# A change to a kernel

A Trainium2 kernel in Tile. Each change is traced through the code before it is run; then its result is given, and at the end why.

## The inputs

From the reference program:

~~~python
kernel_name = 'mk_conv_preact_d2_conv_nhwc96_29db72'
~~~

The reference program's inputs, by name, type and shape:

~~~text
x: float32 [1, 64, 64, 96]
L0_conv_in_proj_w: float32 [96, 384]
L0_conv_conv_w: float32 [192, 1, 3, 3]
L0_conv_conv_b: float32 [192]
L0_conv_x_proj_w: float32 [192, 38]
L0_conv_dt_proj_w: float32 [6, 192]
L0_conv_dt_proj_b: float32 [192]
L0_conv_A_log: float32 [192, 16]
L0_conv_D_skip: float32 [192]
L0_conv_out_proj_w: float32 [192, 96]
L0_conv_ln_g: float32 [192]
L0_conv_ln_b: float32 [192]
L1_conv_W_in: float32 [384, 96]
L1_conv_conv_w: float32 [192, 3]
L1_conv_conv_b: float32 [192]
L1_conv_W_x: float32 [38, 192]
L1_conv_W_dt: float32 [192, 6]
L1_conv_b_dt: float32 [192]
L1_conv_A_log: float32 [192, 16]
L1_conv_D: float32 [192]
L1_conv_W_out: float32 [96, 192]
~~~

## The kernel

This version passes the check below. Parts that the changes do not touch are left out, as marked.

~~~python
from contextlib import ExitStack
import numpy as np
import concourse.bass as bass
import concourse.tile as tile
from concourse import mybir
from concourse._compat import with_exitstack
from concourse.masks import make_identity
F32 = mybir.dt.float32
AF = mybir.ActivationFunctionType
ALU = mybir.AluOpType
PSUM = bass.MemoryType.PSUM
DRAM = bass.MemoryType.DRAM
H = W = 64
L = H * W
C = 96
DI = 192
NS = 16
R = 6
E = R + 2 * NS
P = 128
HALF = DI - P
GRP = 3
NB = 512
NCH = L // NB
CH = 1024
NSC = L // CH
GN_EPS = 1e-5
LN_EPS = 1e-5
UNITS = ([(n,) for n in range(NS)], [(n, n + NS // 2) for n in range(NS // 2)])
A_COL = (0, NS)
CB, DTB, DSK, LNG, LNB, ALOG = 0, 2, 4, 6, 8, 10
NVEC = ALOG + NS + NS // 2
def _log1p_coefficients(degree=9):
    cheb, poly = np.polynomial.chebyshev, np.polynomial.polynomial
    nodes = np.cos((np.arange(degree + 1) + 0.5) * np.pi / (degree + 1))
    at = (nodes + 1) / 2
    in_x = cheb.cheb2poly(cheb.chebfit(nodes, np.log1p(at) / at, degree))
    out = np.zeros(1)
    for a in in_x[::-1]:
        out = poly.polyadd(poly.polymul(out, [-1.0, 2.0]), [a])
    return [float(a) for a in out]
LOG1P = _log1p_coefficients()
WCLASS = ((0, 1, 160), (1, 2, 80), (2, 4, 56), (4, 16, 32))
DIRS = 4
WT = 192
WIN = WCLASS[0][2]
GONE = -105.0
def _log1p_quadratics(degree=8):
    cheb, poly = np.polynomial.chebyshev, np.polynomial.polynomial
    nodes = np.cos((np.arange(degree + 1) + 0.5) * np.pi / (degree + 1))
    at = (nodes + 1) / 2
    in_x = cheb.cheb2poly(cheb.chebfit(nodes, np.log1p(at) / at, degree))
    p = np.zeros(1)
    for a in in_x[::-1]:
        p = poly.polyadd(poly.polymul(p, [-1.0, 2.0]), [a])
    roots = [z for z in poly.polyroots(p) if z.imag > 0]
    assert len(roots) == degree // 2
    return float(p[-1]), [(-float(z.real), float(z.imag) ** 2) for z in roots]
LOG1P_S, LOG1P_Q = _log1p_quadratics()
def free(ap, *dims, at=0):
    return bass.AP(ap.tensor, ap.offset + at, [list(ap.ap[0]), *(list(d) for d in dims)])
def window_classes(t):
    found, at = [], 0
    for lo, hi, steps in WCLASS:
        hi = min(hi, NS // (1 + t))
        found.append((lo, hi - lo, steps, at))
        at += (hi - lo) * DIRS * steps
    return found, at
def reverse(ap):
    part, (step, n) = ap.ap
    return bass.AP(ap.tensor, ap.offset + (n - 1) * step, [list(part), [-step, n]])
def group_norm_scale(nc, sb, ps, grp, stats, name):
    mv = sb.tile([C, 2], F32, name=f"mv_{name}")
    nc.vector.bn_aggr(mv, stats)
    mean, dev, rstd = (sb.tile([C, 1], F32, name=f"{x}_{name}") for x in ("mean", "dev", "rstd"))
    p0 = ps.tile([C, 1], F32, tag="gn", name=f"gn0_{name}")
    nc.tensor.matmul(p0, grp, mv[:, 0:1], start=True, stop=True)
    nc.vector.tensor_scalar(mean, p0, 1.0 / GRP, None, ALU.mult)
    nc.vector.tensor_sub(dev, mv[:, 0:1], mean)
    nc.vector.scalar_tensor_tensor(dev, dev, dev, mv[:, 1:2], ALU.mult, ALU.add)
    p1 = ps.tile([C, 1], F32, tag="gn", name=f"gn1_{name}")
    nc.tensor.matmul(p1, grp, dev, start=True, stop=True)
    nc.vector.tensor_scalar(rstd, p1, 1.0 / GRP, GN_EPS, ALU.mult, ALU.add)
    nc.scalar.activation(rstd, rstd, AF.Sqrt)
    nc.vector.reciprocal(rstd, rstd)
    return mean, rstd
def load_layer(nc, sb, vec, w_z, w_x, dt_w, w_out, name):
    lay = {}
    lay["vec"] = sb.tile([P, NVEC], F32, name=f"vec_{name}")
    nc.sync.dma_start(lay["vec"], vec)
    lay["A"] = sb.tile([P, NVEC - ALOG], F32, name=f"A_{name}")
    nc.scalar.activation(lay["A"], lay["vec"][:, ALOG:], AF.Exp)
    nc.vector.tensor_scalar(lay["A"], lay["A"], -1.0, None, ALU.mult)
    lay["w_z"] = sb.tile([C, 2, P], F32, name=f"wz_{name}")
    nc.scalar.dma_start(lay["w_z"], w_z)
    lay["dt_w"] = sb.tile([R, 2, P], F32, name=f"dtw_{name}")
    nc.scalar.dma_start(lay["dt_w"], dt_w)
    for key, src, n in (("w_x", w_x, E), ("w_out", w_out, C)):
        lay[key] = [
            sb.tile([P, n], F32, name=f"{key}0_{name}"),
            sb.tile([HALF, n], F32, name=f"{key}1_{name}"),
        ]
        nc.sync.dma_start(lay[key][0], src[0:P])
        nc.sync.dma_start(lay[key][1], src[P:DI])
    return lay
def over_inner(nc, out, w, rhs0, rhs1):
    nc.tensor.matmul(out, w[0], rhs0, start=True, stop=False)
    nc.tensor.matmul(out, w[1], rhs1, start=False, stop=True)
def conv_in(nc, lay, u, sb, ps, w_in, conv_w, taps, shifted, dbl, name):
    wi = sb.tile([C, 2 * P], F32, name=f"wi_{name}")
    nc.sync.dma_start(wi, w_in)
    cw = sb.tile([C, taps, 2 * P], F32, name=f"cw_{name}")
    nc.scalar.dma_start(
        cw.rearrange("p k d -> p (k d)"),
        conv_w.rearrange("o k d -> o (k d)").to_broadcast([C, taps * 2 * P]),
    )
    for k in range(taps):
        nc.vector.tensor_mul(cw[:, k, :], cw[:, k, :], wi)
    for c in range(NCH):
        col = bass.ts(c, NB)
        for t in range(2):
            pc = ps.tile([P, NB], F32, tag="conv", bufs=3, name=f"pc_{name}_{c}_{t}")
            for k in range(taps):
                nc.tensor.matmul(
                    pc, cw[:, k, t * P : (t + 1) * P], shifted(c, k),
                    start=(k == 0), stop=(k == taps - 1),
                )
            nc.scalar.activation(
                u[:, t, col], pc, AF.Silu, bias=lay["vec"][:, CB + t : CB + t + 1]
            )
        pd = ps.tile([E, NB], F32, tag="dbl", bufs=2, name=f"pd_{name}_{c}")
        over_inner(nc, pd, lay["w_x"], u[:, 0, col], u[0:HALF, 1, col])
        nc.vector.tensor_copy(dbl[:, col], pd)
def make_dt(nc, tc, lay, t, dt, dbl_dram, name):
    bias = lay["vec"][:, DTB + t : DTB + t + 1]
    with tc.tile_pool(name=f"dt_{name}", bufs=2) as sb, tc.tile_pool(
        name=f"dtp_{name}", bufs=2, space=PSUM
    ) as ps:
        for c in range(NCH):
            col = bass.ts(c, NB)
            low = sb.tile([R, NB], F32, tag="low", name=f"low_{name}_{c}")
            nc.sync.dma_start(low, dbl_dram[0:R, col])
            pv = ps.tile([P, NB], F32, tag="pv", name=f"pv_{name}_{c}")
            nc.tensor.matmul(pv, lay["dt_w"][:, t, :], low, start=True, stop=True)
            e = sb.tile([P, NB], F32, tag="e", name=f"e_{name}_{c}")
            nc.scalar.activation(e, pv, AF.Abs, bias=bias)
            nc.scalar.activation(e, e, AF.Exp, scale=-1.0)
            nc.vector.tensor_scalar(dt[:, col], pv, bias, 0.0, ALU.add, ALU.max)
            p = sb.tile([P, NB], F32, tag="p", name=f"p_{name}_{c}")
            nc.vector.tensor_scalar(p, e, LOG1P[-1], None, ALU.mult)
            for a in LOG1P[-2::-1]:
                nc.vector.scalar_tensor_tensor(p, p, a, e, ALU.add, ALU.mult)
            nc.vector.tensor_add(dt[:, col], dt[:, col], p)
def load_states(nc, out, dbl_dram, first, states, c):
    share = P // len(states)
    for i, n in enumerate(states):
        row = dbl_dram[first + n : first + n + 1, bass.ts(c, CH)]
        nc.sync.dma_start(out[i * share : (i + 1) * share, :], row.to_broadcast([share, CH]))
def scan_tile(nc, lay, t, dt, w, gates, dbl_dram, fold, gate_bias, y, pools, name):
    units = UNITS[t]
    for ui, states in enumerate(units):
        a = lay["A"][:, A_COL[t] + ui : A_COL[t] + ui + 1]
        tag = f"{name}_{ui}"
        b, cc, da = [], [], []
        for c in range(NSC):
            b.append(pools["B"].tile([P, CH], F32, tag="B", name=f"B_{tag}_{c}"))
            load_states(nc, b[c], dbl_dram, R, states, c)
            cc.append(pools["C"].tile([P, CH], F32, tag="C", name=f"C_{tag}_{c}"))
            load_states(nc, cc[c], dbl_dram, R + NS, states, c)
            da.append(pools["dA"].tile([P, CH], F32, tag="dA", name=f"dA_{tag}_{c}"))
            nc.scalar.activation(da[c], dt[:, bass.ts(c, CH)], AF.Exp, scale=a)
        for gi, (backward, cum) in enumerate(gates):
            start = ui == 0 and gi == 0
            stop = ui == len(units) - 1 and gi == len(gates) - 1
            carry = 0.0
            for c in range(NSC)[:: -1 if backward else 1]:
                col = bass.ts(c, CH)
                if gi == 0:
                    nc.vector.tensor_mul(b[c], b[c], w[:, col])
                if cum is None:
                    f, into = b[c], b[c]
                else:
                    into = pools["g"].tile([P, CH], F32, tag="g", name=f"g_{tag}_{gi}_{c}")
                    nc.scalar.activation(into, cum[:, col], AF.Sigmoid, scale=a, bias=gate_bias)
                    nc.vector.tensor_mul(into, into, b[c])
                    f = into
                h = pools["h"].tile([P, CH], F32, tag="h", name=f"h_{tag}_{gi}_{c}")
                if backward:
                    nc.vector.tensor_tensor_scan(
                        reverse(h), reverse(da[c]), reverse(f), carry, ALU.mult, ALU.add
                    )
                    carry = h[:, 0:1]
                else:
                    nc.vector.tensor_tensor_scan(h, da[c], f, carry, ALU.mult, ALU.add)
                    carry = h[:, CH - 1 : CH]
                nc.vector.tensor_mul(into, h, cc[c])
                for k in range(CH // NB):
                    nc.tensor.matmul(
                        y[:, c * CH + k * NB : c * CH + (k + 1) * NB],
                        fold[t], into[:, bass.ts(k, NB)], start=start, stop=stop,
                    )
def layer0_front(nc, tc, out, keep, k, x, xT_dram, name):
    pad = out.tile([C, H + 2, W + 2], F32, name=f"pad{name}")
    nc.gpsimd.memset(pad, 0.0)
    norm = keep.tile([C, 2], F32, name=f"norm0{name}")
    with tc.tile_pool(name=f"front{name}", bufs=1) as sb, tc.tile_pool(
        name=f"frontp{name}", bufs=1, space=PSUM
    ) as ps:
        xt = sb.tile([P, L // P, C], F32, name=f"xt{name}")
# ... lines 210 to 216 left out
        xT = sb.tile([C, L], F32, name=f"xT{name}")
        stats = sb.tile([C, NCH, nc.vector.BN_STATS_DIM], F32, name=f"stats0{name}")
        for c in range(NCH):
            pt = ps.tile([C, NB], F32, tag="tr", bufs=2, name=f"pt{name}_{c}")
            for j in range(NB // P):
                nc.tensor.transpose(pt[:, bass.ts(j, P)], xt[:, c * (NB // P) + j, :], k["ident"])
# ... lines 223 to 226 left out
        rows = NB // W
# ... lines 228 to 236 left out
def tap_weights(nc, sb, w_in, conv_w, taps, name):
    wi = sb.tile([C, 2 * P], F32, name=f"wi_{name}")
    nc.sync.dma_start(wi, w_in)
    cw = sb.tile([C, taps, 2 * P], F32, name=f"cw_{name}")
    nc.scalar.dma_start(
        cw.rearrange("p k d -> p (k d)"),
        conv_w.rearrange("o k d -> o (k d)").to_broadcast([C, taps * 2 * P]),
    )
    for j in range(taps):
        nc.vector.tensor_mul(cw[:, j, :], cw[:, j, :], wi)
    return cw
def softplus(nc, sb, dt, pv, bias, k, shape, name):
    e, acc, q = (sb.tile([P, *shape], F32, tag=f"sp{n}", name=f"sp{n}_{name}") for n in "eaq")
    nc.scalar.activation(e, pv, AF.Abs, bias=bias)
    nc.scalar.activation(e, e, AF.Exp, scale=-1.0)
    nc.scalar.activation(dt, pv, AF.Relu, bias=bias)
    of = e
    for i, (_, b) in enumerate(LOG1P_Q):
        if i:
            q = sb.tile([P, *shape], F32, tag="spq", name=f"spq_{name}_{i}")
        nc.scalar.activation(q, e, AF.Square, bias=k["quad"][:, i : i + 1])
        nc.vector.scalar_tensor_tensor(acc, q, b, of, ALU.add, ALU.mult)
        of = acc
    nc.vector.scalar_tensor_tensor(dt, acc, LOG1P_S, dt, ALU.mult, ALU.add)
def windows(nc, tc, k, lay, uw, keep, dram, flag):
    dblw_dram = dram.tile([E, DIRS, WT], F32, name="dblw_dram")
    classes = [window_classes(t) for t in range(2)]
    n_col = classes[0][1]
    rows_dram = dram.tile([2, 2, n_col], F32, name="rows_dram")
    with tc.tile_pool(name="win", bufs=1) as sb, tc.tile_pool(
        name="winp", bufs=1, space=PSUM
    ) as ps:
        dblw = sb.tile([E, DIRS, WT], F32, name="dblw")
        for h in range(2):
            pd = ps.tile([E, 2, WT], F32, tag="wp", bufs=2, name=f"pdw_{h}")
# ... lines 272 to 289 left out
        for t in range(2):
            found, n_col = classes[t]
            flat = {}
            for part, key in enumerate("BC"):
                flat[key] = sb.tile([P, n_col], F32, name=f"w{key}_{t}")
# ... lines 295 to 300 left out
            dt = sb.tile([P, DIRS, WIN], F32, name=f"wdt_{t}")
            bias = lay["vec"][:, DTB + t : DTB + t + 1]
            for h in range(2):
                two = slice(2 * h, 2 * h + 2)
                pv = ps.tile([P, 2, WIN], F32, tag="wp", bufs=2, name=f"pvw_{t}_{h}")
# ... lines 306 to 309 left out
            w = sb.tile([P, DIRS, WIN], F32, name=f"ww_{t}")
            nc.vector.tensor_mul(w, dt, uw[:, t, :, 0:WIN])
            cum = sb.tile([P, DIRS, WIN], F32, name=f"wcum_{t}")
# ... lines 313 to 316 left out
            da, g = (sb.tile([P, n_col], F32, tag=f"w{n}", name=f"w{n}_{t}") for n in ("da", "g"))
            ends = sb.tile([P, NS // (1 + t), DIRS], F32, name=f"ends_{t}")
# ... lines 319 to 344 left out
            nc.vector.tensor_mul(g, g, flat["B"])
            h = flat["B"]
            nc.vector.tensor_tensor_scan(h, da, g, 0.0, ALU.mult, ALU.add)
            nc.vector.tensor_mul(g, h, flat["C"])
            y = keep.tile([P, DIRS, WT], F32, name=f"wy_{t}")
            nc.gpsimd.memset(y, 0.0)
            for ci, (first, n, steps, at) in enumerate(found):
# ... lines 352 to 355 left out
                total = sb.tile([P, DIRS, steps], F32, name=f"wsum_{t}_{ci}")
# ... lines 357 to 362 left out
            if t == 1:
                both = y
                y = keep.tile([P, DIRS, WT], F32, name="wy_both")
                for h in range(2):
                    py = ps.tile([P, 2, WT], F32, tag="wp", bufs=2, name=f"pyw_{h}")
# ... lines 368 to 372 left out
            worst = sb.tile([P, 1], F32, name=f"worst_{t}")
# ... lines 374 to 379 left out
        pf = ps.tile([1, P], F32, tag="wp", bufs=2, name="pflag")
        nc.tensor.transpose(pf, worst, k["ident"])
        most = sb.tile([1, 1], F32, name="most")
        nc.vector.tensor_reduce(most, pf, mybir.AxisListType.X, ALU.max)
        nc.vector.tensor_scalar(flag, most, GONE, None, ALU.is_gt)
    return ys
def add_windows(nc, v, ys):
    for t, y in enumerate(ys):
        at = t * L
# ... lines 389 to 398 left out
def layer0_short(nc, tc, k, lay, x, w_in, conv_w, v, xT_dram, dram, keep, flag):
    with tc.tile_pool(name="a", bufs=1) as sb, tc.tile_pool(name="ap", bufs=1, space=PSUM) as ps:
        pad, norm = layer0_front(nc, tc, sb, keep, k, x, xT_dram, "")
        cw = tap_weights(nc, sb, w_in, conv_w, 9, "0")
        uw = sb.tile([P, 2, DIRS, WT], F32, name="uw")
        rows, side = NB // W, WT // H
        for t in range(2):
            bias = lay["vec"][:, CB + t : CB + t + 1]
            pe = ps.tile([P, 2, H, side], F32, tag="conv", bufs=3, name=f"pe_{t}")
            for j in range(9):
                nc.tensor.matmul(
                    pe, cw[:, j, t * P : (t + 1) * P],
                    free(pad, (W - side, 2), (W + 2, H), (1, side), at=j // 3 * (W + 2) + j % 3),
                    start=(j == 0), stop=(j == 8),
                )
            for d in (2, 3):
                s = -1 if d == 3 else 1
                at = 2 * H * side - 1 if d == 3 else 0
                nc.scalar.activation(
                    uw[:, t, d, :].rearrange("p (w h) -> p w h", h=H),
                    free(pe, (s, side), (s * side, H), at=at), AF.Silu, bias=bias,
                )
        for c in (0, NCH - 1, *range(1, NCH - 1)):
            col = bass.ts(c, NB)
            for t in range(2):
                pc = ps.tile([P, NB], F32, tag="conv", bufs=3, name=f"pc_0_{c}_{t}")
                for j in range(9):
                    nc.tensor.matmul(
                        pc, cw[:, j, t * P : (t + 1) * P],
                        pad[:, c * rows + j // 3 : (c + 1) * rows + j // 3, j % 3 : j % 3 + W],
                        start=(j == 0), stop=(j == 8),
                    )
                u = sb.tile([P, NB], F32, tag="u", bufs=3, name=f"u_0_{c}_{t}")
                nc.scalar.activation(u, pc, AF.Silu, bias=lay["vec"][:, CB + t : CB + t + 1])
                if c == 0:
                    nc.gpsimd.tensor_copy(uw[:, t, 0, :], u[:, 0:WT])
                if c == NCH - 1:
                    nc.gpsimd.tensor_copy(uw[:, t, 1, :], reverse(u[:, NB - WT : NB]))
                nc.vector.tensor_scalar(v[:, t, col], u, k["d4"][:, t : t + 1], None, ALU.mult)
            if c == NCH - 1:
                ys = windows(nc, tc, k, lay, uw, sb, dram, flag)
        add_windows(nc, v, ys)
    return norm
def layer0_general(nc, tc, k, lay, x, w_in, conv_w, u, xT_dram, dram, keep):
    dbl_rows = dram.tile([E, L], F32, name="dbl_rows")
    dbl_cols = dram.tile([E, L], F32, name="dbl_cols")
    with tc.tile_pool(name="a", bufs=1) as sb, tc.tile_pool(name="ap", bufs=1, space=PSUM) as ps:
        pad, norm = layer0_front(nc, tc, sb, keep, k, x, xT_dram, "g")
        rows = NB // W
        dbl = sb.tile([E, L], F32, name="dbl0")
# ... lines 449 to 452 left out
        )
        nc.sync.dma_start(dbl_rows, dbl)
        dblc = sb.tile([E, L], F32, name="dblc")
        nc.vector.tensor_copy(
            dblc.rearrange("p (w h) -> p w h", h=H), dbl.rearrange("p (h w) -> p w h", w=W)
        )
        nc.scalar.dma_start(dbl_cols, dblc)
    for t in range(2):
        with tc.tile_pool(name=f"seq{t}", bufs=5) as seq:
            def seq_tile(name):
                return seq.tile([P, L], F32, tag="seq", name=f"{name}_{t}")
            def cumulate(dt, name):
                cf, cb = seq_tile(f"cf{name}"), seq_tile(f"cb{name}")
                one = k["ones"][:, 0:1].to_broadcast([P, L])
                nc.vector.tensor_tensor_scan(cf, one, dt, 0.0, ALU.mult, ALU.add)
                nc.vector.tensor_tensor_scan(
                    reverse(cb), one, reverse(dt), 0.0, ALU.mult, ALU.add
                )
                return [(False, cf), (True, cb)]
            dt = seq_tile("dt")
            make_dt(nc, tc, lay, t, dt, dbl_rows, f"g0_{t}")
            w = seq_tile("w")
            nc.vector.tensor_mul(w, dt, u[:, t, :])
            gates = cumulate(dt, "r")
            with ExitStack() as st:
                pools = {
                    k: st.enter_context(tc.tile_pool(name=f"{k}_{t}", bufs=n))
                    for k, n in (("B", 4), ("C", 4), ("dA", 4), ("g", 2), ("h", 2))
                }
                yp = st.enter_context(tc.tile_pool(name=f"y_{t}", bufs=1, space=PSUM))
                y = yp.tile([P, L], F32, tag="y", name=f"yr_{t}")
                scan_tile(nc, lay, t, dt, w, gates, dbl_rows, k["fold"], k["gate_bias"], y, pools, f"r{t}")
                dtc, wc = seq_tile("dtc"), seq_tile("wc")
                for to, of in ((dtc, dt), (wc, w)):
                    nc.scalar.copy(
                        to.rearrange("p (w h) -> p w h", h=H), of.rearrange("p (h w) -> p w h", w=W)
                    )
                for c in range(NCH):
                    col = bass.ts(c, NB)
                    nc.vector.scalar_tensor_tensor(
                        u[:, t, col], u[:, t, col], k["d4"][:, t : t + 1], y[:, col], ALU.mult, ALU.add
                    )
                gates = cumulate(dtc, "c")
                y = yp.tile([P, L], F32, tag="y", name=f"yc_{t}")
                scan_tile(nc, lay, t, dtc, wc, gates, dbl_cols, k["fold"], k["gate_bias"], y, pools, f"c{t}")
                for c in range(NCH):
                    nw = NB // H
                    view = u[:, t, :].rearrange("p (h w) -> p w h", w=W)[:, bass.ts(c, nw), :]
                    nc.vector.tensor_add(
                        view, view, y[:, bass.ts(c, NB)].rearrange("p (w h) -> p w h", h=H)
                    )
    return norm
def layer0_out(nc, tc, k, lay, u, mean0, rstd0, xT_dram, x1, stats):
    with tc.tile_pool(name="e", bufs=2) as sb, tc.tile_pool(name="ep", bufs=2, space=PSUM) as ps:
        gsc = [lay["vec"][:, LNG + t : LNG + t + 1] for t in range(2)]
        bsc = [lay["vec"][:, LNB + t : LNB + t + 1] for t in range(2)]
        mones = k["mones"]
        for c in range(NCH):
            col = bass.ts(c, NB)
            pm = ps.tile([P, NB], F32, tag="pm", name=f"pm_{c}")
            over_inner(nc, pm, mones, u[:, 0, col], u[0:HALF, 1, col])
            sq = sb.tile([P, 2, NB], F32, tag="sq", name=f"sq_{c}")
            for t in range(2):
                nc.vector.tensor_sub(u[:, t, col], u[:, t, col], pm)
                nc.scalar.activation(sq[:, t, :], u[:, t, col], AF.Square)
            pq = ps.tile([P, NB], F32, tag="pq", name=f"pq_{c}")
            over_inner(nc, pq, mones, sq[:, 0, :], sq[0:HALF, 1, :])
            sd = sb.tile([P, NB], F32, tag="sd", name=f"sd_{c}")
            nc.scalar.activation(sd, pq, AF.Sqrt, bias=k["ln_eps"])
            nc.vector.reciprocal(sd, sd)
            for t in range(2):
                nc.vector.scalar_tensor_tensor(
                    u[:, t, col], u[:, t, col], gsc[t], sd, ALU.mult, ALU.mult
                )
        for c in range(NCH):
            col = bass.ts(c, NB)
            xc = sb.tile([C, NB], F32, tag="xc", name=f"xc_{c}")
            nc.sync.dma_start(xc, xT_dram[:, col])
            xn = sb.tile([C, NB], F32, tag="xn", name=f"xn_{c}")
            nc.vector.tensor_scalar(xn, xc, mean0, rstd0, ALU.subtract, ALU.mult)
            for t in range(2):
                pz = ps.tile([P, NB], F32, tag="pz", name=f"pz0_{c}_{t}")
                nc.tensor.matmul(pz, lay["w_z"][:, t, :], xn, start=True, stop=True)
                sz = sb.tile([P, NB], F32, tag="sz", name=f"sz0_{c}_{t}")
                nc.scalar.activation(sz, pz, AF.Silu)
                nc.vector.scalar_tensor_tensor(
                    u[:, t, col], u[:, t, col], bsc[t], sz, ALU.add, ALU.mult
                )
            po = ps.tile([C, NB], F32, tag="po", name=f"po0_{c}")
            over_inner(nc, po, lay["w_out"], u[:, 0, col], u[0:HALF, 1, col])
            nc.vector.tensor_add(x1[:, col], po, xc)
            nc.vector.bn_stats(stats[:, c, :], x1[:, col])
def layer1(nc, tc, k, lay, w_in, conv_w, u, x1, pad1, stats, dbl_1, out):
    with tc.tile_pool(name="f", bufs=1) as sb, tc.tile_pool(name="fp", bufs=1, space=PSUM) as ps:
        mean1, rstd1 = group_norm_scale(nc, sb, ps, k["grp"], stats, "1")
        nc.gpsimd.memset(pad1[:, 0:2], 0.0)
        for c in range(NCH):
            nc.vector.tensor_scalar(
                pad1[:, 2 + c * NB : 2 + (c + 1) * NB], x1[:, bass.ts(c, NB)],
                mean1, rstd1, ALU.subtract, ALU.mult,
            )
        dbl = sb.tile([E, L], F32, name="dbl1")
        conv_in(
            nc, lay, u, sb, ps, w_in, conv_w, 3,
            lambda c, k: pad1[:, c * NB + k : (c + 1) * NB + k], dbl, "1",
        )
        nc.sync.dma_start(dbl_1, dbl)
    for t in range(2):
        with tc.tile_pool(name=f"seq1{t}", bufs=1) as seq:
            dt = seq.tile([P, L], F32, name=f"dt1_{t}")
            make_dt(nc, tc, lay, t, dt, dbl_1, f"1_{t}")
            w = seq.tile([P, L], F32, name=f"w1_{t}")
            nc.vector.tensor_mul(w, dt, u[:, t, :])
            with ExitStack() as st:
                pools = {
                    k: st.enter_context(tc.tile_pool(name=f"{k}1_{t}", bufs=n))
                    for k, n in (("B", 6), ("C", 6), ("dA", 6), ("h", 3))
                }
                yp = st.enter_context(tc.tile_pool(name=f"y1_{t}", bufs=1, space=PSUM))
                y = yp.tile([P, L], F32, tag="y", name=f"y1_{t}")
                scan_tile(
                    nc, lay, t, dt, w, [(False, None)], dbl_1, k["fold"], None, y, pools, f"s{t}"
                )
                for c in range(NCH):
                    col = bass.ts(c, NB)
                    nc.vector.scalar_tensor_tensor(
                        u[:, t, col], u[:, t, col], lay["vec"][:, DSK + t : DSK + t + 1],
                        y[:, col], ALU.mult, ALU.add,
                    )
    with tc.tile_pool(name="g", bufs=2) as sb, tc.tile_pool(name="gp", bufs=2, space=PSUM) as ps:
        for c in range(NCH):
            col = bass.ts(c, NB)
            for t in range(2):
                pz = ps.tile([P, NB], F32, tag="pz", name=f"pz1_{c}_{t}")
                nc.tensor.matmul(
                    pz, lay["w_z"][:, t, :], pad1[:, 2 + c * NB : 2 + (c + 1) * NB],
                    start=True, stop=True,
                )
                sz = sb.tile([P, NB], F32, tag="sz", name=f"sz1_{c}_{t}")
                nc.scalar.activation(sz, pz, AF.Silu)
                nc.vector.tensor_mul(u[:, t, col], u[:, t, col], sz)
            po = ps.tile([P, NB // P, C], F32, tag="po", name=f"po1_{c}")
            for j in range(NB // P):
                tok = slice(c * NB + j * P, c * NB + (j + 1) * P)
                for i, (lhsT, rhs) in enumerate((
                    (u[:, 0, tok], lay["w_out"][0]),
                    (u[0:HALF, 1, tok], lay["w_out"][1]),
                    (x1[:, tok], k["ident"][0:C, 0:C]),
                )):
                    nc.tensor.matmul(po[:, j, :], lhsT, rhs, start=(i == 0), stop=(i == 2))
            ob = sb.tile([P, NB // P, C], F32, tag="ob", name=f"ob_{c}")
            nc.scalar.copy(ob, po)
            nc.sync.dma_start(out[col].rearrange("(k p) d -> p k d", p=P), ob)
@with_exitstack
def tile_kernel(
    ctx: ExitStack, tc: tile.TileContext, x, w_in0, w_z0, cw0, w_x0, dt_w0, w_out0, vec0,
    w_in1, w_z1, cw1, w_x1, dt_w1, w_out1, vec1, out,
):
    nc = tc.nc
    const = ctx.enter_context(tc.tile_pool(name="const", bufs=1))
    dram = ctx.enter_context(tc.tile_pool(name="dram", bufs=1, space=DRAM))
    k = {}
    k["ident"] = ident = const.tile([P, P], F32, name="ident")
    make_identity(nc, ident)
    both = const.tile([P, P], F32, name="both")
    nc.vector.tensor_copy(both, ident)
    nc.vector.tensor_add(both[:, 0:HALF], both[:, 0:HALF], ident[:, HALF:P])
    nc.vector.tensor_copy(both[:, HALF:P], both[:, 0:HALF])
    k["fold"] = (ident, both)
    k["grp"] = grp = const.tile([C, C], F32, name="grp")
    nc.gpsimd.memset(grp, 1.0)
    for sign, base in ((1, 0), (-1, GRP - 1)):
        nc.gpsimd.affine_select(
            out=grp, in_=grp, compare_op=ALU.is_ge, fill=0.0, base=base,
            pattern=[[-GRP * sign, C // GRP], [0, GRP]], channel_multiplier=sign,
        )
    k["ones"] = const.tile([P, P], F32, name="ones")
    nc.gpsimd.memset(k["ones"], 1.0)
    mones = const.tile([P, P], F32, name="mones")
    nc.gpsimd.memset(mones, 1.0 / DI)
    k["mones"] = (mones, mones[0:HALF, :])
    k["gate_bias"] = const.tile([P, 1], F32, name="gate_bias")
    nc.gpsimd.memset(k["gate_bias"], -float(np.log(np.float64(np.float32(1e-12)))))
    k["ln_eps"] = const.tile([P, 1], F32, name="ln_eps")
    nc.gpsimd.memset(k["ln_eps"], LN_EPS)
    k["quad"] = const.tile([P, len(LOG1P_Q)], F32, name="quad")
    for i, (a, _) in enumerate(LOG1P_Q):
        nc.gpsimd.memset(k["quad"][:, i : i + 1], a)
    k["within"] = const.tile([P, DIRS, WIN], F32, name="within")
    nc.gpsimd.memset(k["within"], 1.0)
    nc.gpsimd.memset(k["within"][:, :, 0:1], 0.0)
    lay0 = load_layer(nc, const, vec0, w_z0, w_x0, dt_w0, w_out0, "0")
    lay1 = load_layer(nc, const, vec1, w_z1, w_x1, dt_w1, w_out1, "1")
    k["d4"] = const.tile([P, 2], F32, name="d4")
    nc.vector.tensor_scalar(k["d4"], lay0["vec"][:, DSK : DSK + 2], 4.0, None, ALU.mult)
    xT_dram = dram.tile([C, L], F32, name="xT_dram")
    dbl_1 = dram.tile([E, L], F32, name="dbl_1")
    flag = const.tile([1, 1], mybir.dt.int32, name="flag")
    flag_dram = dram.tile([1, 1], mybir.dt.int32, name="flag_dram")
    def run(general):
        g = "g" if general else ""
        with tc.tile_pool(name=f"res{g}", bufs=1) as res:
            u = res.tile([P, 2, L], F32, name=f"u{g}")
            if general:
                norm = layer0_general(
                    nc, tc, k, lay0, x, w_in0, cw0, u, xT_dram, dram, res
                )
            else:
                norm = layer0_short(
                    nc, tc, k, lay0, x, w_in0, cw0, u, xT_dram, dram, res, flag
                )
                nc.sync.dma_start(flag_dram, flag)
            with tc.tile_pool(name=f"one{g}", bufs=1) as one:
                x1 = one.tile([C, L], F32, name=f"x1{g}")
                pad1 = one.tile([C, L + 2], F32, name=f"pad1{g}")
                stats = one.tile([C, NCH, nc.vector.BN_STATS_DIM], F32, name=f"stats1{g}")
                layer0_out(nc, tc, k, lay0, u, *norm, xT_dram, x1, stats)
                layer1(nc, tc, k, lay1, w_in1, cw1, u, x1, pad1, stats, dbl_1, out)
    run(False)
    open_gates = nc.values_load(flag_dram, min_val=0, max_val=1)
    with tc.If(open_gates > 0):
        run(True)
def _tiles(a):
    return np.concatenate([a[..., :P], a[..., P:], a[..., P:]], axis=-1)
def _vectors(conv_b, dt_b, d, g, b, a_log):
    columns = [_tiles(v).reshape(2, P).T for v in (conv_b, dt_b, d, g, b)]
    low, high = a_log[P:, : NS // 2], a_log[P:, NS // 2 :]
    return np.concatenate([*columns, a_log[:P], np.concatenate([low, high])], axis=1)
def kernel(**inputs):
    import concourse.bacc as _bacc
    from concourse.bass_utils import run_bass_kernel_spmd as _run
    i = {k: np.asarray(v) for k, v in inputs.items()}
    l0 = {k[len("L0_conv_") :]: v for k, v in i.items() if k.startswith("L0_conv_")}
    l1 = {k[len("L1_conv_") :]: v for k, v in i.items() if k.startswith("L1_conv_")}
    w_in1 = l1["W_in"].T
    none = l1["D"]
    arrays = {
        "x": i["x"].reshape(L, C),
        "w_in0": _tiles(l0["in_proj_w"][:, :DI]),
        "w_z0": _tiles(l0["in_proj_w"][:, DI:]).reshape(C, 2, P),
        "cw0": _tiles(l0["conv_w"].reshape(DI, 9).T)[None],
        "w_x0": l0["x_proj_w"],
        "dt_w0": _tiles(l0["dt_proj_w"]).reshape(R, 2, P),
# ... lines 696 to 699 left out
        "w_in1": _tiles(w_in1[:, :DI]),
        "w_z1": _tiles(w_in1[:, DI:]).reshape(C, 2, P),
        "cw1": _tiles(l1["conv_w"].T)[None],
        "w_x1": l1["W_x"].T,
        "dt_w1": _tiles(l1["W_dt"].T).reshape(R, 2, P),
# ... lines 705 to 709 left out
    args = [
        nc.dram_tensor(f"in_{k}", v.shape, mybir.dt.from_np(v.dtype), kind="ExternalInput").ap()
        for k, v in arrays.items()
    ]
    args.append(nc.dram_tensor("out_0", (L, C), F32, kind="ExternalOutput").ap())
# ... lines 715 to 719 left out
~~~

## The check

Each version is built for the chip and then run in the instruction-level simulator with its race detector on. The run must end, and the outputs must be finite and agree with the reference within bounds. A version can fail by a data race, a semaphore race, a deadlock, NaN or inf, wrong values, a read of memory that it has not written, or a refusal by the build. The simulator fills memory that was never written with NaN and refuses most reads of bytes that still belong to an earlier tile. Tile gives a tile its slot at its first write; tiles of one tag take their slots in the order in which the code first writes them, while other ready work may be reordered; a deadlock over slots is found when the kernel is built.

## Change 1, to the kernel above

~~~diff
--- before.py
+++ after.py
@@ -6,6 +6,7 @@
 from concourse._compat import with_exitstack
 from concourse.masks import make_identity
 F32 = mybir.dt.float32
+BF16 = mybir.dt.bfloat16
 AF = mybir.ActivationFunctionType
 ALU = mybir.AluOpType
 PSUM = bass.MemoryType.PSUM
@@ -24,6 +25,9 @@
 NCH = L // NB
 CH = 1024
 NSC = L // CH
+CW = CH + NB
+B_ROWS, DT_ROW, C_ROW = 96, 96, 96 + R
+ROWS = C_ROW + NS
 GN_EPS = 1e-5
 LN_EPS = 1e-5
 UNITS = ([(n,) for n in range(NS)], [(n, n + NS // 2) for n in range(NS // 2)])
@@ -103,6 +107,36 @@
         nc.sync.dma_start(lay[key][0], src[0:P])
         nc.sync.dma_start(lay[key][1], src[P:DI])
     return lay
+def load_layer1(nc, sb, vec, w_z, w_x, dt_w, w_out):
+    lay = {}
+    lay["vec"] = sb.tile([P, NVEC], F32, name="vec_1")
+    nc.sync.dma_start(lay["vec"], vec)
+    lay["A"] = sb.tile([P, NVEC - ALOG], F32, name="A_1")
+    nc.scalar.activation(lay["A"], lay["vec"][:, ALOG:], AF.Exp)
+    nc.vector.tensor_scalar(lay["A"], lay["A"], -1.0, None, ALU.mult)
+    lay["w_z"] = sb.tile([C, 2, P], F32, name="wz_1")
+    nc.scalar.dma_start(lay["w_z"], w_z)
+    lay["dt_w"] = sb.tile([DT_ROW + R, 2, P], F32, name="dtw_1")
+    nc.scalar.dma_start(lay["dt_w"][DT_ROW:], dt_w)
+    lay["w_x"], lay["w_out"] = [], []
+    for t in range(2):
+        raw = sb.tile([P, E], F32, name=f"w_x_raw{t}")
+        w_o = sb.tile([P, C], F32, name=f"w_out{t}_1")
+        for to, src in ((raw, w_x), (w_o, w_out)):
+            if t == 0:
+                nc.sync.dma_start(to, src[0:P])
+            else:
+                nc.sync.dma_start(to[0:HALF], src[P:DI])
+                nc.sync.dma_start(to[HALF:P], src[P:DI])
+        wx = sb.tile([P, ROWS], F32, name=f"w_x{t}_1")
+        nc.gpsimd.memset(wx, 0.0)
+        for copy in range(3):
+            nc.gpsimd.tensor_copy(wx[:, 32 * copy : 32 * copy + NS], raw[:, R : R + NS])
+        nc.gpsimd.tensor_copy(wx[:, DT_ROW : DT_ROW + R], raw[:, 0:R])
+        nc.gpsimd.tensor_copy(wx[:, C_ROW : C_ROW + NS], raw[:, R + NS : E])
+        lay["w_x"].append(wx)
+        lay["w_out"].append(w_o)
+    return lay
 def over_inner(nc, out, w, rhs0, rhs1):
     nc.tensor.matmul(out, w[0], rhs0, start=True, stop=False)
     nc.tensor.matmul(out, w[1], rhs1, start=False, stop=True)
@@ -477,7 +511,7 @@
             with ExitStack() as st:
                 pools = {
                     k: st.enter_context(tc.tile_pool(name=f"{k}_{t}", bufs=n))
-                    for k, n in (("B", 4), ("C", 4), ("dA", 4), ("g", 2), ("h", 2))
+                    for k, n in (("B", 4), ("C", 3), ("dA", 4), ("g", 2), ("h", 2))
                 }
                 yp = st.enter_context(tc.tile_pool(name=f"y_{t}", bufs=1, space=PSUM))
                 y = yp.tile([P, L], F32, tag="y", name=f"yr_{t}")
@@ -542,67 +576,255 @@
             over_inner(nc, po, lay["w_out"], u[:, 0, col], u[0:HALF, 1, col])
             nc.vector.tensor_add(x1[:, col], po, xc)
             nc.vector.bn_stats(stats[:, c, :], x1[:, col])
-def layer1(nc, tc, k, lay, w_in, conv_w, u, x1, pad1, stats, dbl_1, out):
-    with tc.tile_pool(name="f", bufs=1) as sb, tc.tile_pool(name="fp", bufs=1, space=PSUM) as ps:
-        mean1, rstd1 = group_norm_scale(nc, sb, ps, k["grp"], stats, "1")
-        nc.gpsimd.memset(pad1[:, 0:2], 0.0)
-        for c in range(NCH):
+class Layer1:
+    def __init__(self, nc, tc, st, k, lay, w_in, conv_w, x1, stats, c_dram, out, g):
+        self.nc, self.k, self.lay, self.x1, self.c_dram, self.out = nc, k, lay, x1, c_dram, out
+        self.g = g
+        self.pools = {
+            n: st.enter_context(tc.tile_pool(name=f"{n}_1{g}", bufs=b))
+            for n, b in (
+                ("fix", 1), ("xn", 1), ("uz", 2), ("sp", 1), ("dt", 2), ("dup", 2), ("dbl", 1),
+                ("parts", 2), ("split", 1), ("C", 5), ("dA", 4), ("h", 4), ("v", 1), ("ob", 2),
+            )
+        }
+        fix = self.pools["fix"]
+        cw = tap_weights(nc, fix, w_in, conv_w, 3, f"1{g}")
+        self.cw = cw
+        with tc.tile_pool(name=f"gn1{g}", bufs=1, space=PSUM) as ps:
+            mean, self.rstd = group_norm_scale(nc, fix, ps, k["grp"], stats, f"1{g}")
+        self.shift = fix.tile([C, 1], F32, name=f"shift1{g}")
+        nc.vector.scalar_tensor_tensor(
+            self.shift, mean, -1.0, self.rstd, ALU.mult, ALU.mult
+        )
+        self.diag = fix.tile([P, 2, P], F32, name=f"diag{g}")
+        for t in range(2):
             nc.vector.tensor_scalar(
-                pad1[:, 2 + c * NB : 2 + (c + 1) * NB], x1[:, bass.ts(c, NB)],
-                mean1, rstd1, ALU.subtract, ALU.mult,
-            )
-        dbl = sb.tile([E, L], F32, name="dbl1")
-        conv_in(
-            nc, lay, u, sb, ps, w_in, conv_w, 3,
-            lambda c, k: pad1[:, c * NB + k : (c + 1) * NB + k], dbl, "1",
+                self.diag[:, t, :], k["ident"], lay["vec"][:, DSK + t : DSK + t + 1], None, ALU.mult
+            )
+        self.last = fix.tile([P, len(UNITS[0]) + len(UNITS[1])], F32, name=f"last{g}")
+        for n, b, width in (("f", 2, CH), ("y0", 1, CH), ("y1", 1, NB), ("misc", 1, NB)):
+            self.pools[n] = st.enter_context(
+                tc.tile_pool(name=f"{n}_1{g}", bufs=b, space=PSUM)
+            )
+    def tile(self, pool, shape, name, dtype=F32):
+        return self.pools[pool].tile(shape, dtype, tag=name, name=f"{name}{self.g}_{self.at}")
+    def misc(self, shape, name):
+        return self.pools["misc"].tile(shape, F32, tag="misc", name=f"{name}{self.g}_{self.at}")
+    def half1(self, hf):
+        return slice(hf * HALF, (hf + 1) * HALF)
+    def both_tiles(self, name, taps, evict):
+        nc = self.nc
+        for hf in range(2):
+            ps = self.misc([P, NB], f"{name}0{hf}")
+            for j, (w, xn) in enumerate(taps):
+                nc.tensor.matmul(
+                    ps, w[:, 0:P], xn[:, hf * NB : hf * NB + NB],
+                    start=(j == 0), stop=(j == len(taps) - 1),
+                )
+            evict(0, slice(hf * NB, hf * NB + NB), ps)
+            yield
+        ps = self.misc([P, NB], f"{name}1")
+        for j, (w, xn) in enumerate(taps):
+            for hf in range(2):
+                nc.tensor.matmul(
+                    ps[self.half1(hf), :], w[:, P : P + HALF], xn[:, hf * NB : hf * NB + NB],
+                    start=(j == 0), stop=(j == len(taps) - 1),
+                )
+        evict(1, slice(CH, CW), ps)
+        yield
+    def front(self, c, into):
+        nc, k, lay = self.nc, self.k, self.lay
+        self.at = at = c
+        xn = self.tile("xn", [C, CH + 2], "xn")
+        back = 2 if c else 0
+        if not c:
+            nc.gpsimd.memset(xn[:, 0:2], 0.0)
+        nc.scalar.activation(
+            xn[:, 2 - back :], self.x1[:, c * CH - back : (c + 1) * CH], AF.Identity,
+            scale=self.rstd, bias=self.shift,
         )
-        nc.sync.dma_start(dbl_1, dbl)
-    for t in range(2):
-        with tc.tile_pool(name=f"seq1{t}", bufs=1) as seq:
-            dt = seq.tile([P, L], F32, name=f"dt1_{t}")
-            make_dt(nc, tc, lay, t, dt, dbl_1, f"1_{t}")
-            w = seq.tile([P, L], F32, name=f"w1_{t}")
-            nc.vector.tensor_mul(w, dt, u[:, t, :])
-            with ExitStack() as st:
-                pools = {
-                    k: st.enter_context(tc.tile_pool(name=f"{k}1_{t}", bufs=n))
-                    for k, n in (("B", 6), ("C", 6), ("dA", 6), ("h", 3))
-                }
-                yp = st.enter_context(tc.tile_pool(name=f"y1_{t}", bufs=1, space=PSUM))
-                y = yp.tile([P, L], F32, tag="y", name=f"y1_{t}")
-                scan_tile(
-                    nc, lay, t, dt, w, [(False, None)], dbl_1, k["fold"], None, y, pools, f"s{t}"
-                )
-                for c in range(NCH):
-                    col = bass.ts(c, NB)
-                    nc.vector.scalar_tensor_tensor(
-                        u[:, t, col], u[:, t, col], lay["vec"][:, DSK + t : DSK + t + 1],
-                        y[:, col], ALU.mult, ALU.add,
-                    )
-    with tc.tile_pool(name="g", bufs=2) as sb, tc.tile_pool(name="gp", bufs=2, space=PSUM) as ps:
-        for c in range(NCH):
-            col = bass.ts(c, NB)
-            for t in range(2):
-                pz = ps.tile([P, NB], F32, tag="pz", name=f"pz1_{c}_{t}")
+        yield
+        uz = self.tile("uz", [P, 2, CW], "uz")
+        def with_bias(t, col, ps):
+            nc.scalar.activation(
+                uz[:, 0, col], ps, AF.Identity, bias=lay["vec"][:, CB + t : CB + t + 1]
+            )
+        def plain(t, col, ps):
+            nc.scalar.copy(uz[:, 1, col], ps)
+        self.at = at
+        yield from self.both_tiles(
+            "pc", [(self.cw[:, j, :], xn[:, j : j + CH]) for j in range(3)], with_bias
+        )
+        w_z = lay["w_z"].rearrange("c t p -> c (t p)")
+        self.at = at
+        yield from self.both_tiles("pz", [(w_z, xn[:, 2 : 2 + CH])], plain)
+        for i in range(2):
+            nc.scalar.activation(uz[:, i, :], uz[:, i, :], AF.Silu)
+        into["sz"] = uz[:, 1, :]
+        into["u"] = u = uz[:, 0, :]
+        yield
+        self.at = at
+        dbl = self.tile("dbl", [ROWS, CH], "dbl")
+        for hf in range(2):
+            self.at = at
+            ps = self.misc([ROWS, NB], f"pd{hf}")
+            half = self.half1(hf)
+            nc.tensor.matmul(
+                ps, lay["w_x"][0], u[:, hf * NB : hf * NB + NB], start=True, stop=False
+            )
+            nc.tensor.matmul(ps, lay["w_x"][1][half, :], u[half, CH:CW], start=False, stop=True)
+            nc.scalar.copy(dbl[:, hf * NB : hf * NB + NB], ps)
+            yield
+        nc.sync.dma_start(self.c_dram[:, bass.ts(c, CH)], dbl[C_ROW : C_ROW + NS, :])
+        self.at = at
+        e, dt = self.tile("sp", [P, CW], "e"), self.tile("dt", [P, CW], "dt")
+        def v_parts(t, col, ps):
+            bias = lay["vec"][:, DTB + t : DTB + t + 1]
+            nc.scalar.activation(e[:, col], ps, AF.Abs, bias=bias)
+            nc.scalar.activation(dt[:, col], ps, AF.Relu, bias=bias)
+        dt_rows = slice(DT_ROW, DT_ROW + R)
+        yield from self.both_tiles(
+            "pv", [(lay["dt_w"][dt_rows].rearrange("r t p -> r (t p)"), dbl[dt_rows, :])], v_parts
+        )
+        self.at = at
+        nc.scalar.activation(e, e, AF.Exp, scale=-1.0)
+        acc, of = self.tile("sp", [P, CW], "acc"), e
+        for i, (_, b) in enumerate(LOG1P_Q):
+            self.at = at
+            q = self.tile("sp", [P, CW], "q")
+            nc.scalar.activation(q, e, AF.Square, bias=k["quad"][:, i : i + 1])
+            nc.vector.scalar_tensor_tensor(acc, q, b, of, ALU.add, ALU.mult)
+            of = acc
+            if i % 2:
+                yield
+        nc.vector.scalar_tensor_tensor(dt, acc, LOG1P_S, dt, ALU.mult, ALU.add)
+        self.at = at
+        w = self.tile("dt", [P, CW], "w")
+        nc.gpsimd.tensor_mul(w, dt, u)
+        dt1, w1 = self.tile("dup", [P, CH], "dt1"), self.tile("dup", [P, CH], "w1")
+        for to, of in ((dt1, dt), (w1, w)):
+            for share in range(2):
+                for hf in range(2):
+                    nc.sync.dma_start(
+                        to[self.half1(share), hf * NB : hf * NB + NB], of[self.half1(hf), CH:CW]
+                    )
+        into["dt"], into["w"] = (dt[:, 0:CH], dt1), (w[:, 0:CH], w1)
+        yield
+        self.at = at
+        parts = self.tile("parts", [B_ROWS, CH], "parts", BF16)
+        rest = self.tile("split", [B_ROWS, CH], "rest")
+        mid = self.tile("split", [B_ROWS, CH], "mid", BF16)
+        nc.scalar.copy(parts, dbl[0:B_ROWS, :])
+        nc.gpsimd.tensor_sub(rest, dbl[0:B_ROWS, :], parts)
+        nc.scalar.copy(parts[32:64, :], rest[32:64, :])
+        nc.scalar.copy(mid[64:96, :], rest[64:96, :])
+        nc.gpsimd.tensor_sub(parts[64:96, :], rest[64:96, :], mid[64:96, :])
+        into["B"] = parts
+        yield
+    def unit(self, c, i, of):
+        nc, k, lay = self.nc, self.k, self.lay
+        self.at = f"{c}_{i}"
+        t = int(i >= NS)
+        ui = i - t * NS
+        a = lay["A"][:, A_COL[t] + ui : A_COL[t] + ui + 1]
+        cc = self.tile("C", [P, CH], "C")
+        load_states(nc, cc, self.c_dram, 0, UNITS[t][ui], c)
+        da = self.tile("dA", [P, CH], "dA")
+        nc.scalar.activation(da, of["dt"][t], AF.Exp, scale=a)
+        f = self.tile("f", [P, CH], "f")
+        for hf in range(2):
+            nc.tensor.matmul(
+                f[:, bass.ts(hf, NB)], k["pick"][:, i, :], of["B"][:, bass.ts(hf, NB)],
+                start=True, stop=True,
+            )
+        nc.vector.tensor_mul(f, f, of["w"][t])
+        h = self.tile("h", [P, CH], "h")
+        nc.vector.tensor_tensor_scan(
+            h, da, f, self.last[:, i : i + 1] if c else 0.0, ALU.mult, ALU.add
+        )
+        if c < NSC - 1:
+            nc.scalar.copy(self.last[:, i : i + 1], h[:, CH - 1 : CH])
+        nc.gpsimd.tensor_mul(cc, cc, h)
+        if t == 0:
+            if ui == 0:
+                of["y0"] = y = self.tile("y0", [P, CH], "y0")
+                for hf in range(2):
+                    nc.tensor.matmul(
+                        y[:, bass.ts(hf, NB)], self.diag[:, 0, :], of["u"][:, bass.ts(hf, NB)],
+                        start=True, stop=False,
+                    )
+            for hf in range(2):
                 nc.tensor.matmul(
-                    pz, lay["w_z"][:, t, :], pad1[:, 2 + c * NB : 2 + (c + 1) * NB],
-                    start=True, stop=True,
-                )
-                sz = sb.tile([P, NB], F32, tag="sz", name=f"sz1_{c}_{t}")
-                nc.scalar.activation(sz, pz, AF.Silu)
-                nc.vector.tensor_mul(u[:, t, col], u[:, t, col], sz)
-            po = ps.tile([P, NB // P, C], F32, tag="po", name=f"po1_{c}")
+                    of["y0"][:, bass.ts(hf, NB)], k["fold"][0], cc[:, bass.ts(hf, NB)],
+                    start=False, stop=(ui == NS - 1),
+                )
+        else:
+            if ui == 0:
+                of["y1"] = y = self.tile("y1", [P, NB], "y1")
+                nc.tensor.matmul(
+                    y, self.diag[:, 1, :], of["u"][:, CH:CW], start=True, stop=False
+                )
+            for hf in range(2):
+                nc.tensor.matmul(
+                    of["y1"][self.half1(hf), :], k["fold"][1][:, 0:HALF], cc[:, bass.ts(hf, NB)],
+                    start=False, stop=(ui == NS // 2 - 1),
+                )
+    def back(self, c, of):
+        nc, k, lay = self.nc, self.k, self.lay
+        self.at = c
+        v = of["v"]
+        nc.vector.tensor_mul(v[:, CH:CW], of["y1"], of["sz"][:, CH:CW])
+        yield
+        for hf in range(2):
+            self.at = c
+            po = self.misc([P, NB // P, C], f"po{hf}")
+            half = self.half1(hf)
             for j in range(NB // P):
-                tok = slice(c * NB + j * P, c * NB + (j + 1) * P)
                 for i, (lhsT, rhs) in enumerate((
-                    (u[:, 0, tok], lay["w_out"][0]),
-                    (u[0:HALF, 1, tok], lay["w_out"][1]),
-                    (x1[:, tok], k["ident"][0:C, 0:C]),
+                    (v[:, hf * NB + j * P : hf * NB + (j + 1) * P], lay["w_out"][0]),
+                    (v[half, CH + j * P : CH + (j + 1) * P], lay["w_out"][1][half, :]),
+                    (
+                        self.x1[:, c * CH + hf * NB + j * P : c * CH + hf * NB + (j + 1) * P],
+                        k["ident"][0:C, 0:C],
+                    ),
                 )):
                     nc.tensor.matmul(po[:, j, :], lhsT, rhs, start=(i == 0), stop=(i == 2))
-            ob = sb.tile([P, NB // P, C], F32, tag="ob", name=f"ob_{c}")
+            ob = self.tile("ob", [P, NB // P, C], "ob")
             nc.scalar.copy(ob, po)
-            nc.sync.dma_start(out[col].rearrange("(k p) d -> p k d", p=P), ob)
+            nc.sync.dma_start(
+                self.out[c * CH + hf * NB : c * CH + (hf + 1) * NB].rearrange(
+                    "(k p) d -> p k d", p=P
+                ),
+                ob,
+            )
+            yield
+    def gate0(self, c, of):
+        self.at = c
+        of["v"] = self.tile("v", [P, CW], "v")
+        self.nc.vector.tensor_mul(of["v"][:, 0:CH], of["y0"], of["sz"][:, 0:CH])
+    def run(self):
+        n_unit = len(UNITS[0]) + len(UNITS[1])
+        chunks = [{} for _ in range(NSC)]
+        for _ in self.front(0, chunks[0]):
+            pass
+        for c in range(NSC):
+            later = [self.back(c - 1, chunks[c - 1])] if c else []
+            if c + 1 < NSC:
+                later.append(self.front(c + 1, chunks[c + 1]))
+            work = (None for gen in later for _ in gen)
+            for i in range(n_unit):
+                self.unit(c, i, chunks[c])
+                if i == NS:
+                    self.gate0(c, chunks[c])
+                if i >= 1:
+                    next(work, None)
+            for _ in work:
+                pass
+        for _ in self.back(NSC - 1, chunks[-1]):
+            pass
+def layer1(nc, tc, k, lay, w_in, conv_w, x1, stats, c_dram, out, g):
+    with ExitStack() as st:
+        Layer1(nc, tc, st, k, lay, w_in, conv_w, x1, stats, c_dram, out, g).run()
 @with_exitstack
 def tile_kernel(
     ctx: ExitStack, tc: tile.TileContext, x, w_in0, w_z0, cw0, w_x0, dt_w0, w_out0, vec0,
@@ -638,36 +860,48 @@
     k["quad"] = const.tile([P, len(LOG1P_Q)], F32, name="quad")
     for i, (a, _) in enumerate(LOG1P_Q):
         nc.gpsimd.memset(k["quad"][:, i : i + 1], a)
+    k["pick"] = pick = const.tile([B_ROWS, NS + NS // 2, P], BF16, name="pick")
+    for r in range(0, B_ROWS, 32):
+        rows = slice(r, r + 32)
+        for first, n, at, cols in (
+            (0, NS, 0, slice(0, P)),
+            (0, NS // 2, NS, slice(0, HALF)),
+            (NS // 2, NS // 2, NS, slice(HALF, P)),
+        ):
+            width = cols.stop - cols.start
+            nc.gpsimd.tensor_copy(
+                pick[rows, at : at + n, cols],
+                free(ident[rows, :], (1, n), (0, width), at=r + first),
+            )
     k["within"] = const.tile([P, DIRS, WIN], F32, name="within")
     nc.gpsimd.memset(k["within"], 1.0)
     nc.gpsimd.memset(k["within"][:, :, 0:1], 0.0)
     lay0 = load_layer(nc, const, vec0, w_z0, w_x0, dt_w0, w_out0, "0")
-    lay1 = load_layer(nc, const, vec1, w_z1, w_x1, dt_w1, w_out1, "1")
+    lay1 = load_layer1(nc, const, vec1, w_z1, w_x1, dt_w1, w_out1)
     k["d4"] = const.tile([P, 2], F32, name="d4")
     nc.vector.tensor_scalar(k["d4"], lay0["vec"][:, DSK : DSK + 2], 4.0, None, ALU.mult)
     xT_dram = dram.tile([C, L], F32, name="xT_dram")
-    dbl_1 = dram.tile([E, L], F32, name="dbl_1")
+    c_dram = dram.tile([NS, L], F32, name="c_dram")
     flag = const.tile([1, 1], mybir.dt.int32, name="flag")
     flag_dram = dram.tile([1, 1], mybir.dt.int32, name="flag_dram")
     def run(general):
         g = "g" if general else ""
-        with tc.tile_pool(name=f"res{g}", bufs=1) as res:
-            u = res.tile([P, 2, L], F32, name=f"u{g}")
-            if general:
-                norm = layer0_general(
-                    nc, tc, k, lay0, x, w_in0, cw0, u, xT_dram, dram, res
-                )
-            else:
-                norm = layer0_short(
-                    nc, tc, k, lay0, x, w_in0, cw0, u, xT_dram, dram, res, flag
-                )
-                nc.sync.dma_start(flag_dram, flag)
-            with tc.tile_pool(name=f"one{g}", bufs=1) as one:
-                x1 = one.tile([C, L], F32, name=f"x1{g}")
-                pad1 = one.tile([C, L + 2], F32, name=f"pad1{g}")
-                stats = one.tile([C, NCH, nc.vector.BN_STATS_DIM], F32, name=f"stats1{g}")
+        with tc.tile_pool(name=f"one{g}", bufs=1) as one:
+            x1 = one.tile([C, L], F32, name=f"x1{g}")
+            stats = one.tile([C, NCH, nc.vector.BN_STATS_DIM], F32, name=f"stats1{g}")
+            with tc.tile_pool(name=f"res{g}", bufs=1) as res:
+                u = res.tile([P, 2, L], F32, name=f"u{g}")
+                if general:
+                    norm = layer0_general(
+                        nc, tc, k, lay0, x, w_in0, cw0, u, xT_dram, dram, res
+                    )
+                else:
+                    norm = layer0_short(
+                        nc, tc, k, lay0, x, w_in0, cw0, u, xT_dram, dram, res, flag
+                    )
+                    nc.sync.dma_start(flag_dram, flag)
                 layer0_out(nc, tc, k, lay0, u, *norm, xT_dram, x1, stats)
-                layer1(nc, tc, k, lay1, w_in1, cw1, u, x1, pad1, stats, dbl_1, out)
+            layer1(nc, tc, k, lay1, w_in1, cw1, x1, stats, c_dram, out, g)
     run(False)
     open_gates = nc.values_load(flag_dram, min_val=0, max_val=1)
     with tc.If(open_gates > 0):
~~~

### Trace

1. The diff, hunk by hunk.
- Constants: `BF16`, `CW` = 1536, `B_ROWS` = `DT_ROW` = 96, `C_ROW` = 102, `ROWS` = 118.
- `load_layer1`: new `const` tiles. `dt_w` sits on partitions 96..101, `w_x` is laid out as [128, 118], and the tile-1 weights are copied onto both partition halves.
- `layer0_general`: pool "C" goes from 4 slots to 3. B and dA keep 4, g and h keep 2.
- `layer1` becomes class `Layer1`: 14 SBUF pools, PSUM pools f (2×CH), y0, y1 and misc, and interleaved generators.
- `tile_kernel`: bf16 constant `pick`, `c_dram` [16, 4096] in place of `dbl_1`, pools `one` and `res` nested the other way, `pad1` removed.

2. Hunk 3, the facts. `scan_tile` is unchanged and `NSC` = 4096/1024 = 4. For each unit the first loop allocates four tiles of tag "C": `cc.append(pools["C"].tile([P, CH], F32, tag="C", ...))`. Each is first written by `load_states(nc, cc[c], dbl_dram, R + NS, states, c)`, in the order cc0, cc1, cc2, cc3. The only reader is `nc.vector.tensor_mul(into, h, cc[c])`, inside the loop over `gates`. In `layer0_general`, `cumulate` returns `[(False, cf), (True, cb)]`, so each cc[c] is read twice. Can three slots serve four tiles?

3. Unit 0 of `r0` by hand.
- cc0, cc1 and cc2 take slots 0, 1 and 2. The load of cc3 needs one of them released.
- Gate 0 runs forward, c = 0, 1, 2, 3. It reads cc0..cc2 but frees none, because gate 1 reads them again.
- Gate 1 runs `range(NSC)[::-1]`, c = 3, 2, 1, 0. The last readers come in the order cc3, cc2, cc1, cc0.
- The first slot that cc3 could take is freed by the gate 1, c = 2 multiply.

4. Can reordering let the gate 1, c = 2 multiply run without cc3? It reads h(1,2). That scan takes `carry = h[:, 0:1]` of h(1,3), so h(1,3) must be written first. Neither scan needs cc3 as data, so the slots of the other tags decide.
- Tag "h" has 2 slots and first writes in the order h(0,0), h(0,1), h(0,2), h(0,3), h(1,3), h(1,2).
- h(0,3) is read by `tensor_mul(into, h, cc[3])`, which needs cc3, so it keeps its slot.
- h(1,3) takes the second slot once h(0,2) is released. It is also read by a multiply with cc[3], so it keeps that slot too.
- h(1,2) finds no free slot.
- Tag "g" (2 slots) is in the same state. g(0,3) and g(1,3) are each rewritten by the multiply with cc[3] and then read by the `fold` matmuls, so g(1,2) has no slot either.

5. The cycle. The load of cc3 needs a release of cc0, cc1 or cc2. Each release needs a gate 1 multiply at c ≤ 2, and through the carry chain these all need h(1,2). h(1,2) needs an "h" slot, which only a multiply reading cc3 frees. No schedule breaks this. With 4 slots all four tiles were resident at once, and that is exactly the need. The block is traced under `with tc.If(open_gates > 0): run(True)`, and slots are assigned at build whatever `flag` holds at run time. The omitted lines of `layer0_general` (449 to 452) lie before these pools. Finding: a slot deadlock, found at build.

6. Could a refusal come first? PSUM in `Layer1`: f is 2 × 4 KiB = 4 banks, y0 2 banks, y1 1, misc 1 (one tag, `po` is 384 × 4 = 1536 B). The total is 8 of 8. Pool `gn1` closes before these open.

7. SBUF in `Layer1`, KiB per partition: fix about 5.5, xn 4.0, uz 24, sp 18, dt 24, dup 16, dbl 4, parts 4, split 6, C 20, dA 16, h 16, v 6, ob 3, about 167. `one` adds 16.2 and `const` about 16, of which `pick` is 6. That gives about 199 against about 208 usable. In `layer0_general`, `x1` (16) is now open as well: u 32 + seq 80 + pools (4+3+4+2+2) × 4 = 60, + 16 + 16 = about 204.
- In bytes: 32768 + 81920 + 61440 + 16384 = 192512.
- `const`: ident, both, ones, mones 2048; grp 384; within 2560; pick 6144; w_z and dt_w 4096; w_out 1536; w_x and raw 1552; vec and A about 500. About 18800, which corrects the 16 KiB above.
- The sum is about 211500 with `stats`, under about 212,800 by roughly 1.3 KiB before padding. This is tight, and a fourth C slot (4096 B) would exceed it. The fit is probable, not certain. The sum for `layer0_short` cannot be formed, since lines of `windows` and `layer0_front` are left out.

8. Operand legality. The `pv` matmul has lhsT `dt_w[96:102]` and rhs `dbl[96:102]`, both starting at partition 96. The Trainium skill, "TensorE: Matmul & The Clock Gate", lists 0/32/64/96 as tile positions that must match the operands. GpSimd touches only SBUF tiles (wx, xn, rest, parts, cc, w, pick among them). `tensor_mul(f, f, of["w"][t])`, the scan, `gate0` and `back` each take one PSUM input. The `pick` matmul is bf16 by bf16 with start and stop together.

9. PSUM groups. In `both_tiles` the two halves open groups in one bank, on partitions 0..63 and 64..127, which are different quadrants, so neither `start` clears the other's bits. `y1` is started over all 128 partitions by the `diag` matmul. The `pd` and `po` groups add matmuls from different row tiles into one bank (`w_x[1][half, :]` after a K = 128 matmul). The Trainium skill, "PSUM — Partial Sum Buffer", warns that different row tiles need ordering on one bank. This is a possible conflict, at run time only.

10. First reads. `self.last` column i is written at c = 0 and read from c = 1. `mid[64:96]` is written before its read. `c_dram` chunk c is written in `front(c)` before `unit(c, ·)`. `wx` is cleared fully, so all 118 rows of `dbl` are written. The single "v" slot is read by `back(c-1)`, whose three steps are issued at i = 1..3, well before `gate0` at i = 16. `y1` of chunk c-1 is read at i = 1, ahead of the new write at i = 16.

11. Weighing. The cycle of step 5 holds on every schedule and is met at build, before any run-time fault such as that of step 9. Only the tight SBUF sum of step 7 or an operand check could precede it, and neither is shown to fail. The forecast is a deadlock over the three "C" slots in `layer0_general`.

Verdict before the run: it deadlocks (chance of passing: 3 in 100).

### Result

The version deadlocked.

~~~text
DeadlockException: Deadlock detected!
Tile C_r0_0_3_3644 (needed by I-3645, InstDMACopy from kernel.py::192) is waiting for a slot of tag 'C' of pool 'C_0' (bufs=3); all of that tag's slots are held by C_r0_0_0_3626, C_r0_0_1_3632, C_r0_0_2_3638.
Tile wc_0_5097 (needed by I-5099, InstTensorCopy from kernel.py::521) is waiting for a slot of tag 'seq' of pool 'seq0' (bufs=5); all of that tag's slots are held by cbr_0_3602, cfr_0_3601, dt_0_3430, dtc_0_5096, w_0_3599.
Tile g_r0_0_1_2_3692 (needed by I-3693, InstActivation from kernel.py::218) is waiting for a slot of tag 'g' of pool 'g_0' (bufs=2); all of that tag's slots are held by g_r0_0_0_3_3676, g_r0_0_1_3_3684.
Tile B_r0_1_1_3722 (needed by I-3723, InstDMACopy from kernel.py::192) is waiting for a slot of tag 'B' of pool 'B_0' (bufs=4); all of that tag's slots are held by B_r0_0_0_3624, B_r0_0_1_3630, B_r0_0_2_3636, B_r0_1_0_3716.
Tile dA_r0_1_1_3726 (needed by I-3727, InstActivation from kernel.py::205) is waiting for a slot of tag 'dA' of pool 'dA_0' (bufs=4); all of that tag's slots are held by dA_r0_0_0_3628, dA_r0_0_1_3634, dA_r0_0_2_3640, dA_r0_1_0_3720.
If the tiles on a line above must be live at the same time, raise bufs= for their tag or give some of them another tag.
  line 949, in kernel: with tile.TileContext(nc) as tc:
~~~

## Trying a fix

Step 5 found it: `C_r0_0_3` waits while `C_r0_0_0` to `C_r0_0_2` hold all three slots of `C_0`. Four chunks stay live across both gates, so the repair restores a fourth slot and pays its 4096 B from "g", whose tiles live for one iteration.

~~~diff
--- before.py
+++ after.py
@@ -512,5 +512,5 @@
                 pools = {
                     k: st.enter_context(tc.tile_pool(name=f"{k}_{t}", bufs=n))
-                    for k, n in (("B", 4), ("C", 3), ("dA", 4), ("g", 2), ("h", 2))
+                    for k, n in (("B", 4), ("C", 4), ("dA", 4), ("g", 1), ("h", 2))
                 }
                 yp = st.enter_context(tc.tile_pool(name=f"y_{t}", bufs=1, space=PSUM))
~~~

With four C slots the forward gate can finish and the backward gate can release them. One g slot suffices: each tile is written, scanned, multiplied and read by its matmuls before the next is needed, and the carry lies in h. The space total of the failing version is unchanged, though tight with `x1` open and `pick` in `const`. `layer0_short` could still overflow, or a run-time fault in `Layer1` could now show; a pass is more likely. Chance of passing: 77 in 100.

The patched version passed the check.

The run confirms that the patched version builds and passes; it was not run on a chip. Four "C" slots cure the fault rather than quiet the check. What it gives up is overlap between neighbouring "g" tiles in `layer0_general`, and the one C slot that the change had saved. The run does not show that `("g", 1)` was needed for space: `("g", 2)` with four C slots was not tried. No other printed place needs the same mend.

## Why change 1 failed

The rule: a slot returns only after its tile's last access, here its last reader, so a tag needs as many slots as it has tiles live together. Before the change `("C", 4)` matched `NSC` = 4, so every chunk was resident before the backward gate began its releases along `carry`.

On a chip. The build stops while the instructions are being ordered, so no program exists and nothing reaches a chip.

The trace in hindsight. Steps 3 to 5 decided it, and they hold. Step 5 closes the cycle over an "h" slot for h(1,2), while the message lists no "h" wait: that scan first needs its input, so the tile seen waiting is g(1,2), as step 4 also noted.

Step 7 left the space open. The patched version has the same 15 slots in the pools of `layer0_general` as the failing one and builds, which settles that doubt, including `layer0_short`, for which lines of `windows` and `layer0_front` are left out. The possible bank conflict of step 9 was not reported, with the matmuls into `pd` and `po` unchanged.

To carry over. When a change lowers `bufs` for a tag, count the tiles of that tag that must be live together, from first write to last access. A loop that loads each chunk once and reads all chunks forward and then backward along a carry needs one slot per chunk, unless the other tags, here "h" and "g", have slots enough for the backward scans to go on while the reads of the last chunk wait.
